# A change to a kernel

A Trainium2 kernel in raw Bass. Each change is traced through the code before it is run; then its result is given, and at the end why.

## The inputs

From the reference program:

~~~python
kernel_name = 'mk_gnn_preln_d1_gnn_r8_93fdd7'
_drawn_inputs = setup_inputs
def setup_inputs(seed: int=0):
    np.random.seed(seed)
    _w = jnp.asarray
    def _rec_inputs():
        import jax
        import jax.numpy as jnp
        _gk = jax.random.key(seed)
        x = -0.000202 + 1 * jax.random.normal(jax.random.fold_in(_gk, 1), (6250, 128), jnp.float32)
        _s = jax.random.randint(jax.random.fold_in(_gk, 2), (100000,), 0, 6250, jnp.int32)
        _d = jax.random.randint(jax.random.fold_in(_gk, 3), (100000,), 0, 6250, jnp.int32)
        _loop = jnp.arange(6250, dtype=jnp.int32)
        src = jnp.concatenate([_s, _d, _loop])
        dst = jnp.concatenate([_d, _s, _loop])
        _o = jnp.argsort(dst, stable=True)
        src = src[_o]
        dst = dst[_o]
        edge_type_3 = jax.random.randint(jax.random.fold_in(_gk, 12), (206250,), 0, 3, jnp.int32)
        node_type_3 = jax.random.randint(jax.random.fold_in(_gk, 13), (6250,), 0, 3, jnp.int32)
        return (x, src, dst, edge_type_3, node_type_3)
    x, src, dst, edge_type_3, node_type_3 = _rec_inputs()
    def _L0_gnn_setup():
        import jax, jax.numpy as jnp
        import numpy as np
        N_NODES = 6250
        N_EDGES = 100000
        D = 128
        T = 3
        NODE_IN = D + T * D
        key = jax.random.key(seed)
        ks = jax.random.split(key, 8)
        scale = 0.05
        return {'node_feature': jax.random.normal(ks[0], (N_NODES, D), jnp.float32), 'W_e': jax.random.normal(ks[1], (T, D, D), jnp.float32) * scale, 'b_e': jnp.zeros((T, D), jnp.float32), 'W_n': jax.random.normal(ks[2], (T, D, NODE_IN), jnp.float32) * scale, 'b_n': jnp.zeros((T, D), jnp.float32), 'edge_src': jax.random.randint(ks[3], (N_EDGES,), 0, N_NODES, jnp.int32), 'edge_dst': jax.random.randint(ks[4], (N_EDGES,), 0, N_NODES, jnp.int32), 'edge_type': jax.random.randint(ks[5], (N_EDGES,), 0, T, jnp.int32), 'node_type': jax.random.randint(ks[6], (N_NODES,), 0, T, jnp.int32)}
    _L0_gnn_all = _L0_gnn_setup()
    _L0_gnn_in = {k: v for k, v in _L0_gnn_all.items() if k in ('W_e', 'b_e', 'W_n', 'b_n')}
    del _L0_gnn_all
    return {'x': x, 'src': src, 'dst': dst, 'edge_type_3': edge_type_3, 'node_type_3': node_type_3, 'L0_gnn_W_e': _L0_gnn_in['W_e'], 'L0_gnn_b_e': _L0_gnn_in['b_e'], 'L0_gnn_W_n': _L0_gnn_in['W_n'], 'L0_gnn_b_n': _L0_gnn_in['b_n']}
def setup_inputs(seed=0):
    import zlib
    import numpy as np
    out = dict(_drawn_inputs(seed))
    spreads = {'L0_gnn_b_e': (0.0, 0.1), 'L0_gnn_b_n': (0.0, 0.1)}
    factors = {}
    for name, (base, spread) in spreads.items():
        noise = np.random.default_rng([zlib.crc32(name.encode()), seed]).standard_normal(out[name].shape)
        drawn = base * np.exp(spread * noise) if base else spread * noise
        out[name] = jnp.asarray(drawn.astype(out[name].dtype))
    for name, factor in factors.items():
        out[name] = (out[name] * factor).astype(out[name].dtype)
    return out
~~~

## The kernel

This version passes the check below. Parts that the changes do not touch are left out, as marked.

~~~python
import concourse.bass as bass
from concourse import mybir
from contextlib import ExitStack
F32 = mybir.dt.float32
I32 = mybir.dt.int32
BF16 = mybir.dt.bfloat16
F16 = mybir.dt.float16
I16 = mybir.dt.int16
ALU = mybir.AluOpType
ACT = mybir.ActivationFunctionType
AX_X = mybir.AxisListType.X
P = 128
T = 3
EPS = 1e-5
TPG = 4
GE = TPG * P
UN = 4
HN = 8
MN = 8
CHUNKS = (8, 24)
XB = 4
DEVIATE = (6, 23)
FAR = 1 << 20
PAD_SRC = 2666666
PAD_TYPE = -T * PAD_SRC
BATCHES = 26
BW = 2
WT = 15
WE = WT * P
LEAD = 12
SLOTS = 5
OFF = (0, 3, 9, 11)
WID = (8, 8, 7, 9)
WS = 9
MID = 9
WG = 20
D_OFF = (0, 4, 9, 13, 17, 21, 25, 29, 33, 36, 40, 44, 47, 51, 55)
D_WID = (9, 9, 7, 7, 7, 7, 6, 6, 6, 8, 8, 7, 9, 9, 9)
D_WS = 9
D_MID = 27
D_AT = (0, 7, 12)
ROUND = 12582912.0
SL = 64
CUT = (0, 10, 20, 29, 39, 47, 56, 64)
UNITS = ((0, 1), (2, 3), (4, 5, 6))
OWN = ((0, 1, 2, 3), (5, 6, 7, 8), (10, 11, 12, 13, 14))
CROSS = (4, 9)
BG = BW * len(UNITS)
HALF = 64
LEFT = 16
HB = 49
HOTS = 3
WIDE = 8
WAKE = 10
MC = 7
SLOPE = 15.5
SLACK = 64
AHEAD = 72
UNIT = 2.0 ** 24
LANE = (1.0, 16.0, 256.0)
FIELD = (0x00F, 0x0F0, 0x700)
DIGS = 4
RING_S = 6
RING_D = 6
def build(nc, x, src, dst, etype, ntype, w_e, b_e, w_n, b_n, out):
    N, D = x.shape
    E = src.shape[0]
    NB = -(-N // P)
    NF = N // P
    NR = N - NF * P
    NR16 = NR // 16 * 16
    G = -(-E // GE)
    GF = E // GE
    ER = E - GF * GE
    TD = T * D
    NW = BATCHES * BW
    E0 = E - NW * WE
    LR = LEAD + NW
    GD = -(-E0 // GE)
    NS = GD
    SF = E0 // GE
    SR = E0 - SF * GE
    PIECES = len(CUT) - 1
    NQ = T * BATCHES
    NP = D // P + T
    PW = 3 * D + 2
    BP = T * MC
    SB_ = 2
    GB = SB_ + 1
    ES = SB_ * GE
    WC = (WT + 1) // 2
    EW = ES + WC * P
    JT = HB * D_WS
    COUNT = (P, GD - P)
    assert D == P and NR and ER and GF == G - 1 and NB == MC * 7 and NB == HB
    assert SF == GD - 1 and SR and LR <= HALF and LR % 16 == 0 and BW * SL <= 128 and max(D_WID) == D_WS and WT % 2 == 1
    assert HB * max(z - a for a, z in zip(CUT, CUT[1:])) <= 512 and CUT[-1] == SL
    assert EW % 4 == 0 and OFF[-1] + WS == WG and D_OFF[-1] + D_WS == SL and JT < 2048
    assert BW * WE * LANE[-1] < UNIT and SLOPE * G * 1.0 <= N and P < GD <= 2 * P
    table = nc.dram_tensor("message_table", [NB * P, TD], F32, kind="Internal").ap()
    table_rows = table.rearrange("n (t d) -> (n t) d", t=T)
    own_hT = nc.dram_tensor("own_hT", [NB, D, P], F32, kind="Internal").ap()
    D0, D1 = 1, NS - 7
    def group_at(s):
        return NS - 1 - s
    DENSE = [("build", k) for k in range(BG)]
# ... lines 107 to 111 left out
    SPLIT = (-1, -1, -1, 0, 0, 1, 1, 2, 2, 3, 3, 4, 4, 5, 5, 6, 6, 7, 7, 8, 8)
    def splits_at(s):
        return [m for m in range(BP) if SPLIT[m] == s]
    EARLY = BG
    SIZE = {"prod": 3, "finish": 9}
    BUILD_SIZE = (2, 2, 3)
    def size(piece):
        kind, i = piece
        return BUILD_SIZE[i % 3] if kind == "build" else SIZE[kind]
# ... lines 121 to 134 left out
    def reach_s(g):
        return (SLOPE * g - SLACK - MID) // P, (SLOPE * g + AHEAD + WG - 1) // P
    def reach_d(w):
        first = SLOPE / TPG * (E0 // P + w * WT)
        return (first - SLACK - D_MID) // P, (first + AHEAD + SL - 1) // P
    def touches(g, i):
        return reach_s(g)[0] <= i <= reach_s(g)[1]
    def wide_touches(w, i):
        return reach_d(w)[0] <= i <= reach_d(w)[1]
# ... lines 144 to 156 left out
    HAND = dealt([])
    for _ in range(6):
        HAND = dealt([f + 1 for f in plan(HAND)[4]])
    PROD_STEP, LAST, READY, ORDER, FIN = plan(HAND)
    def pieces(s):
        return HAND.get(s, [])
    LATE = [j for j in range(NB) if FIN[j] > LAST[NQ - 2] + 2]
    SECOND = LATE[1::2]
    def bank_last(j):
        return max([k for k in range(j) if (k in SECOND) == (j in SECOND)], default=None)
    STEPS = FIN[-1] + 3
    BLOCK_AT = {i: FIN[j] for j, i in enumerate(ORDER)}
    def gone(i, s):
        return i < 0 or i >= NB or BLOCK_AT[i] <= s - 2
    def finished(s):
        return len([f for f in FIN if f <= s - 2])
    def ring_bases():
        base, at, moves, top = int(reach_s(group_at(0))[1]) - RING_S + 1, {}, {}, int(reach_s(group_at(0))[1])
        for s in range(NS):
            low, high = (max(int(v), 0) for v in reach_s(group_at(s)))
            while gone(top, s) and top > high:
                top -= 1
            if low < base:
                new = top - RING_S + 1
                assert new <= low and new < base, (s, low, top, base)
                moves[s] = (base, new, [(i - base, i - new) for i in range(top, base - 1, -1)], (0, base - new))
                base = new
            assert high < base + RING_S
            at[s] = base
        return at, moves
    def wide_bases():
        base, at, moves, first, seen = int(reach_d(0)[0]), {}, {}, int(reach_d(0)[0]), 0
        for b in range(BATCHES):
            s = LAST[b * T] + 2
            low, high = int(reach_d(b * BW)[0]), int(reach_d(b * BW + BW - 1)[1])
            while gone(first, s) and first < low:
                first += 1
            if high >= base + RING_D:
# ... lines 195 to 201 left out
    BASE_S, MOVES_S = ring_bases()
    BASE_D, MOVES_D = wide_bases()
    MOVED_AT = sorted([(s, "s", s) for s in MOVES_S] + [(LAST[b * T] + 2, "d", b) for b in MOVES_D])
    ADD_S, ADD_D, THROUGH, MOVED = [], [], [], {}
    n = 0
    for s in range(STEPS):
# ... lines 208 to 217 left out
        if s < NS:
            n += 1
            ADD_S.append(n)
        THROUGH.append(n)
    def places(j):
        i, step, out, wait = ORDER[j], FIN[j] + 1, [], THROUGH[READY[ORDER[j]]]
        moved = [(kind, k) for s, kind, k in MOVED_AT if s <= step]
        if any(touches(g, i) for g in range(NS)):
            out.append(("s", i - BASE_S[min(step, NS - 1)]))
        if any(wide_touches(w, i) for w in range(NW)):
            out.append(("d", i - BASE_D[max(b for b in range(BATCHES) if b == 0 or LAST[b * T] + 2 <= step)]))
        return out, max([wait] + [MOVED[m] for m in moved])
    def sums_of(s):
        return [q for q in range(NQ) if LAST[q] + 1 == s]
    def turns_of(s):
        return [q for q in range(NQ) if LAST[q] + 1 == s]
    def adds_of(s):
        return [q for q in range(NQ) if LAST[q] + 2 == s]
    def fin_at(s):
        return [j for j in range(NB) if FIN[j] == s]
    SWITCH = min(p for p in range(NQ * MC) if PROD_STEP[p] >= SPLIT[-1] + 3)
    def slot_of(p):
        return p % 2 if p < SWITCH else p % DIGS
    SLOT_USER = [max([o for o in range(max(p - 2 * DIGS, 0), p) if slot_of(o) == slot_of(p)], default=None)
                 for p in range(NQ * MC)]
    LEFT_OVER, COMING = {}, {}
# ... lines 244 to 254 left out
    CHECK = LAST[NQ - 1] + 2
    with ExitStack() as ctx:
        def sb(name, shape, dt=F32):
            return ctx.enter_context(nc.sbuf_tensor(name, shape, dt))
        def sem(name):
            return ctx.enter_context(nc.semaphore(name))
        ring_s = sb("ring_s", [P, T, LEFT + RING_S * P])
        ring_d = sb("ring_d", [P, T, RING_D * P])
        ring = {"s": ring_s[:, :, LEFT:], "d": ring_d[:, :, :]}
        mem = sb("mem", [P, T * NB * PW // 2])
        planes = mem[:, :].bitcast(BF16).rearrange("p (t h w) -> p t h w", t=T, h=NB)
        raw = mem[:, :].rearrange("p (t h w) -> p t h w", t=T, h=NB)[:, :, :, D // 2:D // 2 + D]
        def chunk(m):
            return m // MC, slice(m % MC * MC, (m % MC + 1) * MC)
# ... lines 269 to 271 left out
        def prep(a, k):
            return a[:, k * EW:(k + 1) * EW]
        def near(a):
            return a[:, 0:ES].rearrange("p (b j) -> p b j", b=SB_)
        def far(a):
            return a[:, ES:EW]
        FW = EW - ES
        SPARE_AT = EW + 4 * FW
        EDGES_AT = SPARE_AT + 7 * TD + 8 * P
# ... lines 281 to 289 left out
        AB = HB * BW * SL
        KEPT = [u for own in OWN for u in own]
        JW = HB * sum(D_WID[u] for u in KEPT)
        JAT = {u: HB * sum(D_WID[v] for v in KEPT if v < u) for u in KEPT}
        JB = max(AB, NB * D)
        arena = sb("arena", [P, JB + -(-JW // 2)])
        counts = [arena[:, a * AB // 2:(a + 1) * AB // 2].bitcast(I16).rearrange("p (h c) -> p h c", h=HB)
                  for a in range(2)]
        jhot = arena[:, JB:].bitcast(BF16)
        xb = arena[:, 0:NB * D]
        wn_raw = arena[:, NB * D:NB * D + T * NP * D].rearrange("p (t i) -> p t i", t=T)
        lhot = sb("lhot", [P, len(KEPT), P], BF16)
        jmid = {u: sb(f"jmid{u}", [P, 1, HB * D_WID[u]], BF16) for u in CROSS}
        lmid = {u: sb(f"lmid{u}", [P, 1, P], BF16) for u in CROSS}
        onehot = sb("onehot", [P, 4, TPG, T * WS])
        iota_c = sb("iota_c", [P, 1])
        iota_j = sb("iota_j", [P, HB * D_WS], F16)
        iota_l = sb("iota_l", [P, P], F16)
        ident = sb("ident", [P, P])
# ... lines 309 to 330 left out
        consts_at = 7 * TD + 6 * P
        off_v = spare[:, consts_at:consts_at + WC]
        wid_v = spare[:, consts_at + WC:consts_at + 2 * WC]
        upper = spare[:, consts_at + 2 * WC:consts_at + 2 * WC + 1]
        firsts = spare[:, consts_at + 2 * WC + 1:consts_at + 2 * WC + 4]
        fields = sb("fields", [P, DIGS * MC * P // 2])
        dig = fields[:, :].bitcast(I16).rearrange("p (s h c) -> p s h c", s=DIGS, h=MC)
        dig_f = fields[:, :].bitcast(F16).rearrange("p (s h c) -> p s h c", s=DIGS, h=MC)
        weT = fields[:, 0:TD]
        be_all = fields[:, TD:TD + TD // 2].bitcast(BF16)
        wnT = sb("wnT", [P, NP, TD])
        bn_all = sb("bn_all", [P, TD], BF16)
        ones = sb("ones", [P, P], BF16)
        pick = sb("pick", [3, 2])
        ntT = sb("ntT", [P, NB])
        mask = sb("mask", [P, T, NB])
        stats = sb("stats", [P, 4, 6])
        mv = sb("mv", [P, NB, 2])
        std = sb("std", [P, NB])
        rstd = sb("rstd", [P, NB])
        nbias = sb("nbias", [P, NB])
        eps = sb("eps", [P, 1])
        zero = sb("zero", [P, 1])
        warm = sb("warm", [P, 1])
        work = mem[:, EDGES_AT + 5 * EW:EDGES_AT + 5 * EW + 4 * TD + 12 * D]
        msg = work[:, 0:4 * TD].rearrange("p (s t) -> p s t", s=4)
        more = rows[:, SB_:SLOTS, :, :].rearrange("p s u d -> p (s u d)")
        def msg_at(i):
            s = i % MN
            return msg[:, s, :] if s < UN else more[:, (s - UN) * TD:(s - UN + 1) * TD]
        h = work[:, 4 * TD:4 * TD + 4 * D].rearrange("p (s d) -> p s d", s=4)
        hT = work[:, 4 * TD + 4 * D:4 * TD + 12 * D].rearrange("p (s d) -> p s d", s=HN)
        own = sb("own", [P, 8 * D])
        xr = own[:, 0:4 * D].rearrange("p (s d) -> p s d", s=4)
        hT_own = own[:, 4 * D:8 * D].rearrange("p (s d) -> p s d", s=4)
        rest_of = [m[:, 0:MC * D].rearrange("p (h d) -> p h d", h=MC) for m in (fields[:, MC * D:], own)]
        fb_h_own = fields[:, 0:D]
        fb_hT_own = fields[:, D:2 * D]
        slots = sb("slots", [BW * SL, 2, D])
        seen = mv[:, :, :].rearrange("p h k -> p (h k)")[:, 0:NQ]
        seen_all = sb("seen_all", [BW * SL, 1])
        seen_ok = sb("seen_ok", [1, 2])
        ps = [ctx.enter_context(nc.psum_tensor(f"ps{i}", [P, 512], F32)) for i in range(8)]
        psT = ps[0:2]
        psH = [ps[2], ps[3], ps[6], ps[7]]
        psE = ps[4:6]
        psS = ps[0]
        psI = ps[1]
        psB = ps[2:5]
        psQ = ps[5:7]
        psF = ps[7]
        def sums_bank(j):
            return psQ[(NQ - 2) % 2] if j in SECOND else psF
        edges_in = sem("edges_in")
        x_in = [sem(f"x_in{i}") for i in range(3)]
        we_in = sem("we_in")
        wn_in = sem("wn_in")
        bias_in = sem("bias_in")
        small_in = sem("small_in")
        zeroed = sem("zeroed")
        consts = sem("consts")
        windows = sem("windows")
        lead_ok = sem("lead_ok")
        ident_ok = sem("ident_ok")
        types_ok = sem("types_ok")
        bias_ok = sem("bias_ok")
        pads = sem("pads")
        xpad = sem("xpad")
        dv = sem("dv")
        w_t = sem("w_t")
        w_c = sem("w_c")
        stat = sem("stat")
        var_ok = sem("var_ok")
        std_ok = sem("std_ok")
        norm_ok = sem("norm_ok")
        idx_ok = sem("idx_ok")
        key_ok = sem("key_ok")
        jkey_ok = sem("jkey_ok")
        low_ok = sem("low_ok")
        turn_t = sem("turn_t")
        turn_a = sem("turn_a")
        turn_d = sem("turn_d")
        ok_all = sem("ok_all")
        ctl_ok = sem("ctl_ok")
        acc_zero = sem("acc_zero")
        h_ok = sem("h_ok")
        h_t = sem("h_t")
        hT_ok = sem("hT_ok")
        tab_mm = sem("tab_mm")
        tab_msg = [sem(f"tab_msg{i}") for i in range(UN)]
        tab_out = [sem(f"tab_out{i}") for i in range(MN)]
        landed = [sem(f"landed{i}") for i in range(SLOTS)]
        hot_ok = sem("hot_ok")
        grp_mm = sem("grp_mm")
        acc_add = sem("acc_add")
        m_in = [sem(f"m_in{i}") for i in range(MC)]
        m_top = sem("m_top")
        m_rest = sem("m_rest")
        m_mid = sem("m_mid")
        m_low = sem("m_low")
# ... lines 431 to 434 left out
        d_build = sem("d_build")
        d_count = sem("d_count")
        d_prod = sem("d_prod")
        d_sum = sem("d_sum")
# ... lines 439 to 469 left out
        ROWS_OUT = [16 * len(range(s, NB, MN)) for s in range(MN)]
        SETS = "AAAAAADDDADAADADA"
        IDX, LOW, KEY, PAIR, OK, TYP = 4, 6, 7, 9, 15, 16
        TURN_AT = (22, 24, 26, 28, 30, 32, 34, 36, 41, 42, 43, 44, 45, 46, 47)
        SHARED = 35
        ZEROED = [(one, t, a) for one in (ring_s, ring_d) for t in range(T) for a in range(0, one.shape[2], GE)]
        EDGE_LOADS = 3 * 6 + 4
        G16 = (SF - P) // 16 * 16
        CUTS = (0,) + CHUNKS + (NB,)
        X_PARTS = -(-(NF - CHUNKS[1]) // XB)
        def blk(i):
            return slice(i * D, (i + 1) * D)
        def act_has(i):
            return i % 2 == 0 or i < SHARED
        def wide_keys(to, m):
            n = 2 * TPG
            b = (m - PAIR) // 3
            return (to[:, :, b * n:(b + 1) * n].rearrange("p w (c h) -> p c h w", h=2),
                    psE[m % 2][:, :].rearrange("p (c h w) -> p c h w", h=2, w=HALF)[:, :, :, LEAD:LR])
        def bank_of(i, p):
            return i // 3 * PIECES + p
        def set_sem(m):
            e = SETS[m]
            return turn_a if e == "A" else turn_d, SETS[:m + 1].count(e)
        block = ctx.enter_context(nc.Block())
        @block.sync
        def _(sp):
            def load_x_rows(a, b, c):
                sp.dma_start(xb[:, a * D:b * D],
                             x[a * P:b * P, :].rearrange("(b p) d -> p b d", p=P)).then_inc(x_in[c], 16)
            arrays = ((e_src, src), (e_typ, etype), (e_dst, dst))
            def first_groups(to, e0):
                sp.dma_start(near(to)[0:P, 0, :], e0[0:P * GE]
                             .rearrange("(r j) -> r j", j=GE)).then_inc(edges_in, 16)
            def more_groups(to, e0):
                sp.dma_start(near(to)[0:G16, 1, :], e0[P * GE:(P + G16) * GE]
                             .rearrange("(r j) -> r j", j=GE)).then_inc(edges_in, 16)
            def last_groups(to, e0):
                sp.dma_start(near(to)[G16:SF - P, 1, :], e0[(P + G16) * GE:SF * GE]
                             .rearrange("(r j) -> r j", j=GE)).then_inc(edges_in, 16)
                sp.dma_start(near(to)[SF - P:GD - P, 1, 0:SR], e0[SF * GE:E0]
                             .rearrange("(r j) -> r j", r=1)).then_inc(edges_in, 16)
            def dense_tiles(e0):
                return e0[E0 - LEAD * WE:E].rearrange("(w u j) -> w u j", u=WT, j=P)
            def dense_rows(to, e0):
                here = far(to).rearrange("p (c j) -> p c j", j=P)
                for h in range(2):
                    sp.dma_start(here[h * HALF:h * HALF + LR, 0:WC - h, :],
                                 dense_tiles(e0)[:, h:WT:2, :]).then_inc(edges_in, 16)
# ... lines 519 to 550 left out
            def load_planes(m):
                if m >= MC:
                    sp.wait_ge(m_top, m - MC + 1)
                t, at = chunk(m)
                sp.dma_start(raw[:, t, at, :], table[at.start * P:at.stop * P, t * D:(t + 1) * D]
                             .rearrange("(h p) d -> p h d", p=P)).then_inc(m_in[m % MC], 16)
            def load_x(j):
                i = ORDER[j]
                if j >= 4:
                    sp.wait_ge(o_st[j % 4], 16 * (j // 4))
                n = min(P, N - i * P)
                sp.dma_start(xr[0:n, j % 4, :], x[i * P:i * P + n, :]).then_inc(x_ld[j % 4], 16)
                sp.dma_start(hT_own[:, j % 4, :], own_hT[i, :, :]).then_inc(hT_ld[j % 4], 16)
            def store(j):
                i = ORDER[j]
                sp.wait_ge(fin_ok, j + 1)
                n = min(P, N - i * P)
                sp.dma_start(out[i * P:i * P + n, :], xr[0:n, j % 4, :]).then_inc(o_st[j % 4], 16)
# ... lines 569 to 582 left out
        def _(pool):
# ... lines 584 to 594 left out
            pool.iota(bound[:, SB_:GB], [[0, 1]], base=E0 // P - LEAD * WT, channel_multiplier=WT,
                      allow_small_or_imprecise_dtypes=True).then_inc(consts, 1)
            pool.iota(iota_j[:, :], [[1, HB * D_WS]], base=1, channel_multiplier=0,
                      allow_small_or_imprecise_dtypes=True).then_inc(consts, 1)
            pool.iota(iota_l[:, :], [[1, P]], base=1, channel_multiplier=0,
# ... lines 600 to 638 left out
        def _(pe):
            n = [0]
            def weight(a):
                if n[0] >= 2:
                    pe.wait_ge(w_c, n[0] - 1)
                pe.transpose(psT[n[0] % 2][:, 0:P], a, ident[:, :]).then_inc(w_t, 1)
                n[0] += 1
            pe.wait_ge(consts, 6)
            for k in range(WAKE):
                pe.matmul(psE[k % 2][:, 0:HB * WIDE], iota_l[:, :], iota_j[:, 0:HB * WIDE], start=True, stop=True)
            pe.wait_ge(ident_ok, 1)
            pe.wait_ge(we_in, 16)
            for t in range(T):
                weight(we_raw[:, t, :])
            def tr(i):
                pe.wait_ge(h_ok, i + 1)
                pe.transpose(psT[i % 2][:, 0:P], h[:, i % UN, :], ident[:, :]).then_inc(h_t, 1)
            def mm(i):
# ... lines 657 to 667 left out
                pe.matmul(psH[s][:, 0:TD], hT[:, i % HN, :], weT[:, :], start=False, stop=True).then_inc(tab_mm, 1)
            def turn(m, n, cols):
                if m >= 2:
                    pe.wait_ge(*set_sem(m - 2))
                for u in range(n):
                    t = pe.transpose(psE[m % 2][:, u * P:(u + 1) * P], cols(u), ident[:, :])
                t.then_inc(turn_t, 1)
            def row(m, n, col):
                pe.wait_ge(*set_sem(m - 2))
                for b in range(n):
                    t = pe.matmul(psE[m % 2][0:1, b * P:(b + 1) * P], col(b), ident[:, :], start=True, stop=True)
                t.then_inc(turn_t, 1)
            def part(u):
                return slice(u * P, (u + 1) * P)
            pe.wait_ge(w_c, n[0])
            tr(0)
            for i in range(NB):
                if i + 1 < NB:
                    tr(i + 1)
                mm(i)
                if i in TURN_AT:
                    m = TURN_AT.index(i)
                    if m < IDX:
                        if m == 0:
                            pe.wait_ge(wn_in, 16)
                        turn(m, T, lambda t: wn_raw[:, t, m * D:(m + 1) * D])
                    elif m < LOW:
                        if m == IDX:
                            pe.wait_ge(idx_ok, 1)
                        turn(m, TPG, lambda u: e_idx[:, m - IDX, part(u)])
                    elif m < KEY:
                        pe.wait_ge(low_ok, 1)
                        row(m, GB, lambda b: lo[:, b:b + 1])
                    elif m < PAIR:
                        if m == KEY:
                            pe.wait_ge(key_ok, 1)
                        turn(m, TPG, lambda u: near(e_key)[:, m - KEY, part(u)])
                    else:
                        if m == PAIR:
                            pe.wait_ge(jkey_ok, 1)
                        b, a = divmod(m - PAIR, 3)
                        turn(m, TPG, lambda u: e_jlo[:, a, part(TPG * b + u)])
            pe.wait_ge(ok_all, 1)
            row(OK, 1, lambda b: all_ok[:, 0:1])
            pe.wait_ge(types_ok, 1)
            turn(TYP, 1, lambda t: nt_f)
            for k in range(UN):
                pe.wait_ge(tab_msg[k], len(range(k, NB, UN)))
            pe.wait_ge(*set_sem(OK))
            pe.wait_ge(*set_sem(TYP))
            def gathered(s):
                pe.wait_ge(landed[s % SLOTS], 16 * TPG * (s // SLOTS + 1))
                pe.wait_ge(hot_ok, s + 1)
                if s >= 1:
                    pe.wait_ge(acc_add, ADD_S[s - 1])
                to = psS[:, 0:T * WG].rearrange("p (t w) -> p t w", t=T)
                for u in range(TPG):
                    m = pe.matmul(to[:, :, OFF[u]:OFF[u] + WS], rows[:, s % SLOTS, u, :],
                                  onehot[:, s % 4, u, :].rearrange("p (t w) -> p t w", t=T),
                                  start=(u == 0), stop=(u == TPG - 1), skip_group_check=True)
                m.then_inc(grp_mm, 1)
            def hots(i, u):
                if u in CROSS:
                    return lmid[u][:, 0, :], jmid[u][:, 0, :]
                return lhot[:, KEPT.index(u), :], jhot[:, JAT[u]:JAT[u] + HB * D_WID[u]]
            def count(i):
                pe.wait_ge(dhot_ok, i + 1)
                for p in UNITS[i % 3]:
                    m = bank_of(i, p)
                    if m >= 3:
                        pe.wait_ge(d_count, m - 2)
                    low, high = CUT[p], CUT[p + 1]
                    tiles = [u for u in range(WT) if D_OFF[u] < high and D_OFF[u] + D_WID[u] > low]
                    for u in tiles:
                        a, z = max(D_OFF[u], low), min(D_OFF[u] + D_WID[u], high)
                        rows_hot, cols_hot = hots(i, u)
                        t = pe.matmul(psB[m % 3][:, HB * (a - low):HB * (z - low)], rows_hot,
                                      cols_hot[:, HB * (a - D_OFF[u]):HB * (z - D_OFF[u])],
                                      start=(u == tiles[0]), stop=(u == tiles[-1]), skip_group_check=True)
                    t.then_inc(d_build, 1)
            def product(i):
                q, c = divmod(i, MC)
                t = q % T
                if c == 0 and q >= 2:
                    pe.wait_ge(acc_add, ADD_D[q - 2])
                if i < BP:
                    pe.wait_ge(m_low, i + 1)
                pe.wait_ge(dig_ok, i + 1)
                for e in range(MC):
                    m = pe.matmul(psQ[q % 2][0:BW * SL, 0:3 * D + 1], dig_f[:, slot_of(i), e, :],
                                  planes[:, t, c * MC + e, 0:3 * D + 1], start=(c + e == 0),
                                  stop=(c == MC - 1 and e == MC - 1))
                m.then_inc(d_prod, 1)
            def turn_slots(q):
                pe.wait_ge(d_sum, q + 1)
                pe.transpose(psQ[q % 2][:, 3 * D:3 * D + BW * SL], slots[:, q % 2, :],
                             ident[0:BW * SL, 0:BW * SL]).then_inc(d_turn, 1)
            def finish(j):
                pe.wait_ge(hT_ld[j % 4], 16 * (j // 4 + 1))
                to = sums_bank(j)
                if bank_last(j) is not None:
                    pe.wait_ge(fin_ok, bank_last(j) + 1)
                if j in SECOND:
                    pe.wait_ge(acc_add, ADD_D[NQ - 2])
                pe.matmul(to[:, 0:TD], ones[:, :], bn_all[:, :], start=True, stop=False)
                pe.matmul(to[:, 0:TD], hT_own[:, j % 4, :], wnT[:, 0, :], start=False, stop=False)
                held, count = places(j)
                pe.wait_ge(acc_add, count)
                for k, (kind, at) in enumerate(held):
                    for t in range(T):
                        m = pe.matmul(to[:, 0:TD], ring[kind][:, t, at * P:(at + 1) * P], wnT[:, 1 + t, :],
                                      start=False, stop=(k == len(held) - 1 and t == T - 1))
                m.then_inc(fin_mm, 1)
            for kind, i in DENSE[0:EARLY]:
                count(i)
            for s in range(STEPS):
                if s < NS:
                    gathered(s)
                for j in fin_at(s - 1):
                    finish(j)
                for kind, i in pieces(s)[:2]:
                    if kind == "build":
                        count(i)
                    else:
                        product(i)
# ... lines 793 to 799 left out
                if s == CHECK + 1:
                    pe.wait_ge(d_count, BATCHES * BW * PIECES)
                    pe.wait_ge(seen_in, 1)
                    pe.matmul(psB[0][0:1, 0:P], seen_all[:, 0:1], ident[:, :], start=True, stop=True).then_inc(seen_t, 1)
            pe.wait_ge(ctl_ok, 1)
            rest = pe.value_load(flag[0:1, 0:1], min_val=0, max_val=1)
            with pe.If(rest > 0):
                turns = pe.alloc_register("turns")
                pe.reg_mov(turns, 16 * TPG)
                with pe.Fori(0, G) as r:
                    pe.wait_ge(fb_land, pe.snap(turns, min_val=1))
                    pe.reg_add(turns, turns, 16 * TPG)
                    with pe.Fori(0, NB) as k:
                        pe.wait_ge(fb_hot, r * NB + (k + 1))
                        for u in range(TPG):
                            m = pe.matmul(psS[:, 0:TD], rows[:, 0, u, :], fb_one[:, u, :],
                                          start=(u == 0), stop=(u == TPG - 1))
                        m.then_inc(fb_mm, 1)
# ... lines 818 to 828 left out
        def _(act):
# ... lines 830 to 836 left out
            def weight(o, a):
                act.wait_ge(w_t, n[0] + 1)
                act.copy(o, psT[n[0] % 2][:, 0:a]).then_inc(w_c, 1)
                n[0] += 1
            def deviations(c):
                a, b = CUTS[c], CUTS[c + 1]
                act.wait_ge(var_ok, c + 1)
                act.activation(std[:, a:b], mv[:, a:b, 1], ACT.Sqrt, bias=eps[:, 0:1]).then_inc(std_ok, 1)
            def norm(i):
                act.activation(h[:, i % UN, :], xb[:, blk(i)], ACT.Relu, scale=rstd[:, i:i + 1],
                               bias=nbias[:, i:i + 1]).then_inc(h_ok, 1)
            def copy_t(i):
                act.wait_ge(h_t, i + 1)
                if i >= HN:
                    act.wait_ge(tab_mm, i - HN + 1)
                    act.wait_ge(hT_out[i % HN], 16 * (i // HN))
                act.copy(hT[:, i % HN, :], psT[i % 2][:, 0:P]).then_inc(hT_ok, 1)
            def relu(i):
                act.wait_ge(tab_mm, i + 1)
                if i >= MN:
                    act.wait_ge(tab_out[i % MN], 16 * (i // MN))
                act.activation(msg_at(i), psH[i % UN][:, 0:TD], ACT.Relu).then_inc(tab_msg[i % UN], 1)
            def take(m):
                act.wait_ge(turn_t, m + 1)
                if m < IDX:
                    act.copy(wnT[:, m, :], psE[m % 2][:, 0:TD]).then_inc(turn_a, 1)
                    return
                if m < LOW:
                    b = m - IDX
                    act.copy(idx[:, b * P:b * P + COUNT[b], :].rearrange("p g u -> p u g"),
                             psE[m % 2][:, :].rearrange("p (u g) -> p u g", u=TPG)[:, :, 0:COUNT[b]]).then_inc(turn_a, 1)
                    return
                act.copy(*wide_keys(wkey if (m - PAIR) % 3 else jkey, m)).then_inc(turn_a, 1)
            act.wait_ge(zeroed, 2)
            act.activation(warm[:, :], eps[:, 0:1], ACT.Sqrt, bias=zero[:, 0:1])
            deviations(0)
            for t in range(T):
                weight(weT[:, t * D:(t + 1) * D], P)
            act.wait_ge(norm_ok, 1)
            norm(0)
            for i in range(NB):
                if i + 1 < NB:
                    if i + 1 in DEVIATE:
                        deviations(DEVIATE.index(i + 1) + 1)
                    if i + 1 in CHUNKS:
                        act.wait_ge(norm_ok, CHUNKS.index(i + 1) + 2)
                    norm(i + 1)
                copy_t(i)
                if i >= 1 and act_has(i - 1):
                    relu(i - 1)
                if i - 1 in TURN_AT and SETS[TURN_AT.index(i - 1)] == "A":
                    take(TURN_AT.index(i - 1))
            relu(NB - 1)
            act.wait_ge(turn_t, TYP + 1)
            act.copy(ntT[:, :], psE[TYP % 2][:, 0:NB]).then_inc(turn_a, 1)
            def counted(i):
                q, k = divmod(i, BG)
                if k == 0 and q >= 2:
                    act.wait_ge(dig_ok, (q - 1) * BP)
                for p in UNITS[i % 3]:
                    m, n = bank_of(i, p), CUT[p + 1] - CUT[p]
                    a = k // 3 * SL + CUT[p]
                    act.wait_ge(d_build, m + 1)
                    act.copy(counts[q % 2][:, :, a:a + n],
                             psB[m % 3][:, 0:HB * n].rearrange("p (w h) -> p h w", w=n)).then_inc(d_count, 1)
            def plane_top(m):
                t, at = chunk(m)
                act.wait_ge(m_in[m % MC], 16 * (m // MC + 1))
                act.copy(planes[:, t, at, 0:D], raw[:, t, at, :]).then_inc(m_top, 1)
            def plane_mid(m):
                t, at = chunk(m)
                act.wait_ge(m_rest, m + 1)
                act.copy(planes[:, t, at, D:2 * D], rest_of[m % 2]).then_inc(m_mid, 1)
            for i in range(3):
                counted(i)
            plane_top(0)
            counted(3)
            plane_top(1)
            plane_mid(0)
            plane_top(2)
            counted(4)
            plane_mid(1)
            counted(5)
            plane_mid(2)
            act.wait_ge(turn_d, SETS[:OK + 1].count("D"))
            for s in range(STEPS):
                if s > 0:
                    for m in splits_at(s - 1):
                        plane_mid(m)
                for kind, i in pieces(s):
                    if kind == "build":
                        counted(i)
                for m in splits_at(s):
                    plane_top(m)
            act.wait_ge(ctl_ok, 1)
            rest = act.value_load(flag[0:1, 0:1], min_val=0, max_val=1)
            with act.If(rest > 0):
                act.wait_ge(d_prod, NQ * MC)
                for a in range(4):
                    act.wait_ge(o_st[a], 16 * len(range(a, NB, 4)))
                edges = (src, etype, dst)
                with act.Fori(0, GF) as r:
                    act.wait_ge(fb_free, r + 1)
                    for a in range(3):
                        act.dma_start(fb_raw[:, a, :].unsqueeze(1), edges[a][0:GF * GE].rearrange("(g p u) -> p g u", u=TPG, p=P)
                                      [:, bass.ds(r, 1), :]).then_inc(fb_in, 16)
                act.wait_ge(fb_free, GF + 2)
                for a in range(3):
                    m = ER // TPG
                    act.dma_start(fb_raw[0:m, a, :], edges[a][GF * GE:GF * GE + m * TPG]
                                  .rearrange("(p u) -> p u", u=TPG)).then_inc(fb_in, 16)
                    act.dma_start(fb_raw[m:m + 1, a, 0:ER % TPG], edges[a][GF * GE + m * TPG:E]
                                  .rearrange("(p u) -> p u", p=1)).then_inc(fb_in, 16)
                act.wait_ge(fb_add, G * NB)
                def again(i, n, at):
                    act.wait_ge(fb_row, i + 1)
                    act.dma_start(xr[0:n, 0, :], x[at, :]).then_inc(fb_x, 16)
                    act.wait_ge(fb_x, i * 16 + 16)
                    act.activation(fb_h_own, xr[:, 0, :], ACT.Relu, scale=rstd[:, bass.ds(i, 1)],
                                   bias=nbias[:, bass.ds(i, 1)]).then_inc(fb_h, 1)
                    act.copy(fb_stage[:, :, :], nodes[:, :, bass.ds(i * P, P)])
                    act.wait_ge(fb_t, i + 1)
                    act.copy(fb_hT_own, psF[:, TD:TD + P]).then_inc(fb_hT, 1)
                    act.wait_ge(fb_row, i + 2)
                    act.dma_start(out[at, :], xr[0:n, 0, :]).then_inc(fb_out, 16)
                    act.wait_ge(fb_out, i * 16 + 16)
# ... lines 963 to 966 left out
        def _(dve):
            c = [0]
            def link(ins):
                c[0] += 1
                ins.then_inc(dv, 1)
                dve.wait_ge(dv, c[0])
# ... lines 973 to 994 left out
            link(dve.tensor_tensor(bound[:, SB_:GB], bound[:, SB_:GB], upper[:, :], ALU.subtract))
            def three_rows(b, to):
                part, top = bias_p, bias_h
                left = bias[b]
                for k in range(2):
                    link(dve.tensor_copy(top[:, k, :], left))
                    link(dve.scalar_tensor_tensor(out=part[:, k, :], in0=top[:, k, :], scalar=pick[:, k:k + 1], in1=left,
                                                  op0=ALU.mult, op1=ALU.add))
                    left = part[:, k, :]
                return dve.tensor_copy(to, left)
            def sums(i):
                dve.bn_stats(stats[:, i % 4, :], xb[:, blk(i)]).then_inc(stat, 1)
            def moments(i):
                dve.wait_ge(stat, i + 1)
                return dve.bn_aggr(mv[:, i, :], stats[:, i % 4, :])
            def chunk_stats(a, b, whole=True):
                sums(a)
                for i in range(a, b):
                    if i + 1 < b:
                        sums(i + 1)
                    m = moments(i)
                if whole:
                    m.then_inc(var_ok, 1)
            def inverses(k):
                a, b = CUTS[k], CUTS[k + 1]
                dve.wait_ge(std_ok, k + 1)
                link(dve.reciprocal(rstd[:, a:b], std[:, a:b]))
                dve.scalar_tensor_tensor(out=nbias[:, a:b], in0=mv[:, a:b, 0], scalar=-1.0, in1=rstd[:, a:b],
                                         op0=ALU.mult, op1=ALU.mult).then_inc(norm_ok, 1)
            def relu(i):
                dve.wait_ge(tab_mm, i + 1)
                if i >= MN:
                    dve.wait_ge(tab_out[i % MN], 16 * (i // MN))
                dve.tensor_scalar(msg_at(i), psH[i % UN][:, 0:TD], 0.0, None, ALU.max).then_inc(tab_msg[i % UN], 1)
# ... lines 1029 to 1036 left out
            def parts(a, u):
                return near(a)[:, :, u * P:(u + 1) * P]
            def tile(a, u):
                return far(a)[:, u * P:(u + 1) * P]
            def level(a):
                return a[:, 0:SB_].unsqueeze(2)
# ... lines 1043 to 1072 left out
            def unsigned(a):
                return a.bitcast(mybir.dt.uint32)
# ... lines 1075 to 1090 left out
            dve.tensor_scalar(e_jlo[:, 2, :].bitcast(I32), far(e_typ), 2.0 ** 25, 127 * 2.0 ** 23, ALU.mult, ALU.add)
            link(dve.scalar_tensor_tensor(out=e_jlo[:, 0, :], in0=far(e_rel), scalar=float(HB), in1=e_hi,
                                          op0=ALU.mult, op1=ALU.add))
            link(dve.scalar_tensor_tensor(out=e_jlo[:, 0, :], in0=e_jlo[:, 0, :], scalar=1.0,
# ... lines 1095 to 1100 left out
            def hot(s):
                if s >= 4:
                    dve.wait_ge(grp_mm, s - 3)
                dve.tensor_tensor(onehot[:, s % 4, :, :], iota_b, key[:, group_at(s), :].unsqueeze(2).to_broadcast(shape),
                                  ALU.is_equal).then_inc(hot_ok, 1)
            def dense_hot(i):
                b, k = divmod(i, BG)
                w, kind = b * BW + k // 3, k % 3
                if i >= 3:
                    o = i - 3 if kind == 2 else i - 2
                    dve.wait_ge(d_build, bank_of(o, UNITS[o % 3][-1]) + 1)
                def column_hot(to, u):
                    dve.tensor_scalar(to, iota_j[:, 0:HB * D_WID[u]], jkey[:, w, u:u + 1], wkey[:, w, u:u + 1],
                                      ALU.is_equal, ALU.mult)
                numbers = iota_l[:, :] if i < 2 else iota_n
                for u in OWN[kind]:
                    column_hot(jhot[:, JAT[u]:JAT[u] + HB * D_WID[u]], u)
                if kind < 2:
                    u = CROSS[kind]
# ... lines 1120 to 1125 left out
                dve.tensor_tensor(lhot[:, at:at + n, :], numbers.unsqueeze(1).to_broadcast(full),
                                  lkey[:, w, u:u + n].unsqueeze(2).to_broadcast(full),
                                  ALU.is_equal).then_inc(dhot_ok, 1)
            def taken(m, to, n):
                dve.wait_ge(turn_t, m + 1)
                return to.rearrange("p g u -> p u g"), psE[m % 2][:, :].rearrange("p (u g) -> p u g", u=TPG)[:, :, 0:n]
            def take_low():
                dve.wait_ge(turn_t, LOW + 1)
                got = psE[LOW % 2]
                for base in sorted(set(BASE_S.values())):
                    here = [group_at(s) for s in range(NS) if BASE_S[s] == base]
                    m = dve.tensor_scalar(col_s[:, min(here):max(here) + 1], got[0:1, min(here):max(here) + 1],
                                          float(LEFT - P * base), 0.0, ALU.add, ALU.max)
                wide = got[0:1, SB_ * P + LEAD:SB_ * P + LR].rearrange("p (b k) -> p b k", k=BW)
                for base in sorted(set(BASE_D.values())):
# ... lines 1141 to 1144 left out
                dve.wait_ge(turn_d, 1)
                dve.tensor_scalar(col_s[:, 0:GD], col_s[:, 0:GD], float(LEFT + RING_S * P - WG), None, ALU.min)
                link(dve.tensor_scalar(col_d[:, :, 0:BW], col_d[:, :, 0:BW], float(RING_D * P - SL), None, ALU.min))
            def take_key(b):
                dve.tensor_copy(*taken(KEY + b, key[:, b * P:b * P + COUNT[b], :], COUNT[b])).then_inc(turn_d, 1)
            def take_low_bits(b):
                m = PAIR + 3 * b + 1
                dve.wait_ge(turn_t, m + 1)
                to, got = wide_keys(lkey, m)
                dve.tensor_scalar(to, got, 1.0, None, ALU.add).then_inc(turn_d, 1)
            relu(SHARED)
            take_low()
# ... lines 1157 to 1162 left out
            link(dve.tensor_reduce(all_ok[:, :], e_ok, AX_X, ALU.min))
            dve.sem_inc(ok_all, 1)
            relu(SHARED + 8)
            take_low_bits(0)
            dve.wait_ge(turn_a, 1)
            own_w = wnT[:, 0, :].rearrange("p (t o) -> p t o", t=T)
            dve.tensor_tensor(own_w, own_w, ident[:, :].unsqueeze(1).to_broadcast([P, T, D]), ALU.add)
            dve.wait_ge(small_in, 32)
            dve.tensor_copy(nt_f, nt_raw).then_inc(types_ok, 1)
            relu(SHARED + 10)
            dve.wait_ge(turn_a, SETS[:PAIR + 3].count("A"))
            dve.wait_ge(turn_d, SETS[:PAIR + 2].count("D"))
            dense_hot(0)
            relu(SHARED + 12)
            take_low_bits(1)
            dve.wait_ge(turn_a, SETS[:PAIR + 6].count("A"))
            dve.wait_ge(turn_d, SETS[:PAIR + 5].count("D"))
            dense_hot(1)
            assert SHARED + 12 == NB - 2
            dve.wait_ge(turn_t, OK + 1)
            link(dve.tensor_reduce(rest_row[:, :], psE[OK % 2][0:1, 0:P], AX_X, ALU.min))
            dve.sem_inc(turn_d, 1)
            cols = [dve.alloc_register(f"col{k}") for k in range(4)]
            dense_cols = [dve.alloc_register(f"dense_col{k}") for k in range(4)]
            def at_col(reg, width, most):
                return bass.ds(dve.snap(reg, min_val=0, max_val=most), width)
            def add_to(there, sums_, count):
                if count > 1:
                    dve.wait_ge(acc_add, count - 1)
                dve.tensor_tensor(there, sums_, there, ALU.add).then_inc(acc_add, 1)
            def add_scaled(there, sums_, scale, count):
                if count > 1:
                    dve.wait_ge(acc_add, count - 1)
                dve.scalar_tensor_tensor(out=there, in0=sums_, scalar=scale, in1=there,
                                         op0=ALU.mult, op1=ALU.add).then_inc(acc_add, 1)
            def shift(one, move, step, count):
                steps_, (a, n) = move[2], move[3]
                dve.wait_ge(fin_mm, finished(step))
                for k, (was, now) in enumerate(steps_):
                    dve.wait_ge(acc_add, count - len(steps_) - 1 + k)
                    dve.tensor_copy(one[:, :, now * P:(now + 1) * P], one[:, :, was * P:(was + 1) * P]).then_inc(acc_add, 1)
                dve.wait_ge(acc_add, count - 1)
                dve.memset(one[:, :, a * P:(a + n) * P], 0.0).then_inc(acc_add, 1)
            def add(s):
                g = group_at(s)
                if s == 0 or g % 4 == 3:
                    dve.load(cols, col_s[0:1, g - g % 4:g - g % 4 + 4])
                dve.wait_ge(grp_mm, s + 1)
                add_to(ring_s[:, :, at_col(cols[g % 4], WG, LEFT + RING_S * P - WG)], psS[:, 0:T * WG].rearrange("p (t w) -> p t w", t=T), ADD_S[s])
            def dense_add(q):
                b, t = divmod(q, T)
                if t == 0:
                    if b in MOVES_D:
                        shift(ring["d"], MOVES_D[b], LAST[q] + 2, MOVED["d", b])
                    dve.load(dense_cols, col_d[0:1, b, :])
                dve.wait_ge(d_turn, q + 1)
                for k in range(BW):
                    add_scaled(ring_d[:, t, at_col(dense_cols[k], SL, RING_D * P - SL)],
                               psQ[q % 2][:, 3 * D + k * SL:3 * D + (k + 1) * SL], UNIT / LANE[t], ADD_D[q] - BW + k + 1)
            def digits(p):
                q, c = divmod(p, MC)
                b, t = divmod(q, T)
                if p % BP == 0:
                    dve.wait_ge(d_count, BW * PIECES * (b + 1))
                if SLOT_USER[p] is not None:
                    dve.wait_ge(d_prod, SLOT_USER[p] + 1)
                if p == SWITCH:
                    dve.wait_ge(m_low, BP)
                dve.tensor_scalar(dig[:, slot_of(p), :, :], counts[b % 2][:, c * MC:(c + 1) * MC, :], FIELD[t], None,
                                  ALU.bitwise_and).then_inc(dig_ok, 1)
            def all_seen():
                dve.wait_ge(d_sum, NQ)
                link(dve.tensor_reduce(seen_all[:, :], seen[:, :], AX_X, ALU.add))
                dve.sem_inc(seen_in, 1)
            def judge():
                dve.wait_ge(seen_t, 1)
                link(dve.tensor_reduce(seen_ok[:, 0:1], psB[0][0:1, 0:P], AX_X, ALU.add))
                link(dve.scalar_tensor_tensor(out=seen_ok[:, 1:2], in0=seen_ok[:, 0:1], scalar=float(NW * WE),
                                              in1=rest_row[:, :], op0=ALU.is_equal, op1=ALU.mult))
                dve.tensor_scalar(flag[:, 0:1], seen_ok[:, 1:2], -1.0, 1.0, ALU.mult, ALU.add).then_inc(ctl_ok, 1)
            def dense_sum(q):
                dve.wait_ge(d_prod, (q + 1) * MC)
                if q >= 2:
                    dve.wait_ge(d_turn, q - 1)
                dve.tensor_scalar(seen[:, q:q + 1], psQ[q % 2][0:BW * SL, 3 * D:3 * D + 1], UNIT / LANE[q % T], None, ALU.mult)
                dve.tensor_reduce(slots[:, q % 2, :], psQ[q % 2][0:BW * SL, 0:3 * D].rearrange("p (v d) -> p d v", v=3),
                                  AX_X, ALU.add).then_inc(d_sum, 1)
            def plane_rest(m):
                t, at = chunk(m)
                dve.wait_ge(m_top, m + 1)
                if m >= 2:
                    dve.wait_ge(m_low, m - 1)
                dve.tensor_tensor(rest_of[m % 2], raw[:, t, at, :], planes[:, t, at, 0:D], ALU.subtract).then_inc(m_rest, 1)
            def plane_low(m):
                t, at = chunk(m)
                dve.wait_ge(m_mid, m + 1)
                dve.tensor_tensor(planes[:, t, at, 2 * D:3 * D], rest_of[m % 2], planes[:, t, at, D:2 * D],
                                  ALU.subtract).then_inc(m_low, 1)
            def finish(j):
                i = ORDER[j]
                dve.wait_ge(x_ld[j % 4], 16 * (j // 4 + 1))
                dve.wait_ge(fin_mm, j + 1)
                for t in range(T):
                    if t:
                        dve.wait_ge(fin_part, (T - 1) * j + t)
                    dve.scalar_tensor_tensor(out=xr[:, j % 4, :], in0=sums_bank(j)[:, t * D:(t + 1) * D], scalar=mask[:, t, i:i + 1],
                                             in1=xr[:, j % 4, :], op0=ALU.mult, op1=ALU.add).then_inc(
                                                 fin_part if t < T - 1 else fin_ok, 1)
# ... lines 1271 to 1324 left out
            with dve.If(rest > 0):
# ... lines 1326 to 1329 left out
                def rest_group(r):
# ... lines 1331 to 1339 left out
                    with dve.Fori(0, NB) as k:
# ... lines 1341 to 1345 left out
                        there = nodes[:, :, bass.ds(k * P, P)]
                        dve.tensor_tensor(there, psS[:, 0:TD].rearrange("p (n t) -> p t n", t=T), there,
                                          ALU.add).then_inc(fb_add, 1)
                        dve.wait_ge(fb_add, r * NB + (k + 1))
# ... lines 1350 to 1371 left out
_INS = ["x", "src", "dst", "edge_type_3", "node_type_3", "L0_gnn_W_e", "L0_gnn_b_e", "L0_gnn_W_n", "L0_gnn_b_n"]
def kernel(**inputs):
# ... lines 1374 to 1379 left out
    for name in _INS:
        a = _np.ascontiguousarray(inputs[name])
        arrays[f"in_{name}_dram"] = a
        args.append(nc.dram_tensor(f"in_{name}_dram", a.shape, _mybir.dt.from_np(a.dtype), kind="ExternalInput").ap())
    shape = _np.shape(inputs["x"])
    out = nc.dram_tensor("out_dram", shape, _mybir.dt.float32, kind="ExternalOutput").ap()
# ... lines 1386 to 1389 left out
~~~

## The check

Each version is built for the chip and then run in the instruction-level simulator with its race detector on. The run must end, and the outputs must be finite and agree with the reference within bounds. A version can fail by a data race, a semaphore race, a deadlock, NaN or inf, wrong values, a read of memory that it has not written, or a refusal by the build. The simulator fills memory that was never written with NaN and refuses most reads of bytes that still belong to an earlier tile.

## Change 1, to the kernel above

~~~diff
--- before.py
+++ after.py
@@ -379,6 +379,8 @@
         psB = ps[2:5]
         psQ = ps[5:7]
         psF = ps[7]
+        def group_sums(s):
+            return psS[:, s % 2 * P:s % 2 * P + T * WG].rearrange("p (t w) -> p t w", t=T)
         def sums_bank(j):
             return psQ[(NQ - 2) % 2] if j in SECOND else psF
         edges_in = sem("edges_in")
@@ -718,9 +720,9 @@
             def gathered(s):
                 pe.wait_ge(landed[s % SLOTS], 16 * TPG * (s // SLOTS + 1))
                 pe.wait_ge(hot_ok, s + 1)
-                if s >= 1:
-                    pe.wait_ge(acc_add, ADD_S[s - 1])
-                to = psS[:, 0:T * WG].rearrange("p (t w) -> p t w", t=T)
+                if s >= 2:
+                    pe.wait_ge(acc_add, ADD_S[s - 2])
+                to = group_sums(s)
                 for u in range(TPG):
                     m = pe.matmul(to[:, :, OFF[u]:OFF[u] + WS], rows[:, s % SLOTS, u, :],
                                   onehot[:, s % 4, u, :].rearrange("p (t w) -> p t w", t=T),
@@ -1208,7 +1210,7 @@
                 if s == 0 or g % 4 == 3:
                     dve.load(cols, col_s[0:1, g - g % 4:g - g % 4 + 4])
                 dve.wait_ge(grp_mm, s + 1)
-                add_to(ring_s[:, :, at_col(cols[g % 4], WG, LEFT + RING_S * P - WG)], psS[:, 0:T * WG].rearrange("p (t w) -> p t w", t=T), ADD_S[s])
+                add_to(ring_s[:, :, at_col(cols[g % 4], WG, LEFT + RING_S * P - WG)], group_sums(s), ADD_S[s])
             def dense_add(q):
                 b, t = divmod(q, T)
                 if t == 0:
~~~

### Trace

1. The hunks, in order.
 - Hunk 1 adds `group_sums(s)`, a view of `psS` (`ps[0]`, one 2 KiB bank) at fp32 columns `s % 2 * P` to `s % 2 * P + T * WG`, that is 0:60 or 128:188.
 - Hunk 2, PE `gathered(s)`: the wait on `acc_add` goes from `ADD_S[s - 1]` for s >= 1 to `ADD_S[s - 2]` for s >= 2, and the output becomes `group_sums(s)`.
 - Hunk 3, DVE `add(s)`: the source of `add_to` becomes `group_sums(s)`.

2. Shapes. `T * WG` is 3*20 = 60, and `rearrange("p (t w) -> p t w", t=T)` gives [128, 3, 20]. `OFF[3] + WS` = 11+9 = 20 = WG. The largest column is 188 of 512. Python precedence reads `s % 2 * P` as `(s % 2) * P`, so 0 or 128. The slices are legal, and the reader and the writer use the same s. Addressing closes.

3. Which bank holds the halves? `psS = ps[0]`, and each `ps{i}` is [P, 512] F32 = 2048 bytes, exactly one bank. So both halves lie in the same bank and the same four quadrants. The buffers are two, the bank is one.

4. Accumulation flags. Four matmuls per group, `start=(u == 0)`. The start of group s+1 clears the written bits of the whole bank, columns of group s included. Does that hurt group s? PE issues all four matmuls of s before those of s+1, and the Trainium skill (PSUM) says matmuls land in issue order, with only bits cleared and data kept. Group s is complete by then, so its sums survive. Within a group, u=0 writes window columns 0:9 per t, u=1 writes 3:12, u=2 9:18, u=3 11:20; bits set or clear behave as before. Values close.

5. What did the removed wait order? In the old code, trip s=1 waited for `acc_add >= ADD_S[0]`, the increment of DVE's `add_to` for group 0, which reads psS. So PE never wrote bank 0 while DVE read it.

6. Now by hand, s=0: PE waits `landed[0]`, `hot_ok >= 1`, writes columns 0:60, `grp_mm` = 1. s=1: waits `landed[1]` and `hot_ok >= 2`; no `acc_add` wait. It writes 128:188 of bank 0. Meanwhile DVE `add(0)` waits `grp_mm >= 1` and reads columns 0:60 of bank 0. Do any other waits order these two?

7. Candidate: `hot_ok >= s + 1`. DVE issues `hot(s)`; if hot(1) came after add(0) in DVE order, with completion, it would close the gap. But `onehot` has four slots and `hot(s)` waits `grp_mm, s - 3`, which is meant for hots running ahead; the constant `HOTS = 3` points to hot(s+3) being issued around add(s). The DVE step loop is in left-out lines, so its exact order is not visible. With any lead of one or more, hot(s+1) precedes add(s), and the wait does not order them.

8. Candidate: `landed`. Gathers use SLOTS = 5 row slots, and a slot's reuse depends on the group's matmul, five back, not on add(s-1). That gives no order against add(0) for s=1.

9. Candidate: the PE work between gathered(s) and gathered(s+1): `finish(j)` for `fin_at(s - 1)`, and pieces of the step. A `product` waits `dig_ok`, a DVE increment, and `count` waits `dhot_ok`. If DVE issues those after add(s), their wait might order that step, but only at steps that have such a piece and that placement. `product` at c == 0 waits `acc_add, ADD_D[q - 2]`, which is sparse. Nothing shows this for every one of about 200 steps (NS = GD, between 129 and 256).

10. Middle trip, s=50: PE waits `acc_add >= ADD_S[48]`, so add(48) is done, while add(49) may be reading columns 128:188 of bank 0 as PE writes 0:60 of it. The last trip, NS-1, is alike. Byte overlap is absent: s and s-2 share a half, and `ADD_S[s - 2]` closes that reuse.

11. Is different bytes in one bank enough? The Trainium skill (PSUM) states that TensorE writing and VectorE reading one bank x quadrant at once raises a collision, at disjoint columns as well, and that guarding goes by bank. The check lists a PSUM bank conflict among the races.

12. Deadlock? The new wait is weaker than the old one on a monotone counter, so no new cycle appears. Semaphore counts are unchanged.

13. The other users of ps[0], `psT` before and the fallback after, keep their own waits: PE waits `tab_msg` for every block before gathered(0), and psT's copies precede these. These close.

14. Weighing: values, shapes and counts hold; the one fault is PE writing a half of bank 0 while DVE's add of the previous group reads the other half, unordered at s=1 and nearly every later trip. Only the unseen placement of `hot` could order them, and the four-slot onehot argues against it. The forecast is a bank conflict reported as a data race.

Verdict before the run: it fails with a data race (chance of passing: 10 in 100).

### Result

The version failed with a data race.

~~~text
PsumBankConflict: PSUM bank conflict (core 0): DVE READ(ps0) and the earlier PE WRITE(ps0) both use PSUM bank 0, partitions 0-31, and nothing orders them: the earlier instruction is PE instruction #273 and engine DVE is only synchronized with PE instructions through #269.
Prior Instruction I-3845 :  PE Matmult out=[dt.float32@ps0_set+139:[[512, 128], [20, 3], [1, 9]]] in=[dt.float32@onehot_set+189:[[432, 128], [1, 27]], dt.float32@rows_set+896:[[2560, 128], [1, 128]]] start_tensor_calc=False stop_tensor_calc=True tile_size=(128, 128) tile_position=(0, 0)  update:S[grp_mm]++1
Current Instruction I-13838 : DVE TensorTensor out=[dt.float32@ring_s_set:R[DVE_tmp_13841][[2352, 128], [784, 3], [1, 20]]] in=[dt.float32@ps0_set:[[512, 128], [1, 60]], dt.float32@ring_s_set:R[DVE_tmp_13841][[2352, 128], [784, 3], [1, 20]]] op=AluOpType.add  update:S[acc_add]++1
~~~

## Trying a fix

Steps 3, 6 and 11 found it: PE #273 writes `ps0_set+139` (128 + `OFF[3]`), the last matmul of group 1, while DVE reads `ps0_set` columns 0:60 for group 0, synchronized only through #269. A repair must put alternate groups in two banks; `psI` is the printed spare.

~~~diff
--- before.py
+++ after.py
@@ -381,5 +381,5 @@
         psF = ps[7]
         def group_sums(s):
-            return psS[:, s % 2 * P:s % 2 * P + T * WG].rearrange("p (t w) -> p t w", t=T)
+            return (psS, psI)[s % 2][:, 0:T * WG].rearrange("p (t w) -> p t w", t=T)
         def sums_bank(j):
             return psQ[(NQ - 2) % 2] if j in SECOND else psF
~~~

Even groups now use `ps[0]` and odd ones `ps[1]`, so PE writes one bank while DVE reads the other, and `ADD_S[s - 2]` guards reuse of each. No PSUM is added. Earlier `psT` use of `ps[1]` likely ends before `gathered(0)`, as for `ps[0]`. The main risk is a left-out use of `psI` during the step loop; no printed line shows one. Semaphore counts stay as they are, so a pass is likely. Chance of passing: 87 in 100.

The patched version failed with a data race.

~~~text
PsumBankConflict: PSUM bank conflict (core 0): DVE READ(ps1) and the earlier PE WRITE(ps1) both use PSUM bank 1, partitions 0-31, and nothing orders them: the earlier instruction is PE instruction #273 and engine DVE is only synchronized with PE instructions through #265. Two engines may not access one 2048-byte PSUM bank within the same 32-partition quadrant at the same time, reads included and whether or not their bytes overlap (here partitions 0-127 on PE and 0-127 on DVE): the bank is one single-ported RAM per partition and the hardware does not arbitrate. On trn2 the NEFF runs to completion and NRT reports TRAINIUM_NC_ERROR_TYPE_PSUM_COLLISION (NRT_EXEC_COMPLETED_WITH_ERR, code 1004), a colliding read can return corrupted data and a colliding Activation or DVE write is mostly dropped; measured for every pairing of a PE write, an Activation read or write and a DVE read or write in one block, clean across quadrants and across banks. Order the two with a semaphore wait, or put them on different banks. (neuron-cc's scheduler fences such pairs, in a pass concourse does not run; Tile 
~~~

### A second try, on top of the first

The first try fell short: `ps0` is gone from the message, but `ps1` is no spare. DVE reads it while synchronized only through #265, and #273 is group 1's last matmul. `add(1)` waits `grp_mm >= 2`, which covers #273, so the reader is another, unprinted use of `psI`; likely it holds constants such as `iota_n`, read all through the steps. The message is cut before its instructions. Every bank is then owned: `psQ` and `psF` carry products and finishes, and a `psB` bank has 490 of 512 columns in use. A repair that gives the odd groups a bank of their own has to free one. `count` uses three `psB` banks by `m % 3`, and two suffice once reuse waits for bank m - 2's copy, `d_count >= m - 1`. That frees `psB[2]` for odd groups; both sides of the counts must switch together.

~~~diff
--- before.py
+++ after.py
@@ -381,5 +381,5 @@
         psF = ps[7]
         def group_sums(s):
-            return (psS, psI)[s % 2][:, 0:T * WG].rearrange("p (t w) -> p t w", t=T)
+            return (psS, psB[2])[s % 2][:, 0:T * WG].rearrange("p (t w) -> p t w", t=T)
         def sums_bank(j):
             return psQ[(NQ - 2) % 2] if j in SECOND else psF
@@ -737,6 +737,6 @@
                 for p in UNITS[i % 3]:
                     m = bank_of(i, p)
-                    if m >= 3:
-                        pe.wait_ge(d_count, m - 2)
+                    if m >= 2:
+                        pe.wait_ge(d_count, m - 1)
                     low, high = CUT[p], CUT[p + 1]
                     tiles = [u for u in range(WT) if D_OFF[u] < high and D_OFF[u] + D_WID[u] > low]
@@ -744,5 +744,5 @@
                         a, z = max(D_OFF[u], low), min(D_OFF[u] + D_WID[u], high)
                         rows_hot, cols_hot = hots(i, u)
-                        t = pe.matmul(psB[m % 3][:, HB * (a - low):HB * (z - low)], rows_hot,
+                        t = pe.matmul(psB[m % 2][:, HB * (a - low):HB * (z - low)], rows_hot,
                                       cols_hot[:, HB * (a - D_OFF[u]):HB * (z - D_OFF[u])],
                                       start=(u == tiles[0]), stop=(u == tiles[-1]), skip_group_check=True)
@@ -901,5 +901,5 @@
                     act.wait_ge(d_build, m + 1)
                     act.copy(counts[q % 2][:, :, a:a + n],
-                             psB[m % 3][:, 0:HB * n].rearrange("p (w h) -> p h w", w=n)).then_inc(d_count, 1)
+                             psB[m % 2][:, 0:HB * n].rearrange("p (w h) -> p h w", w=n)).then_inc(d_count, 1)
             def plane_top(m):
                 t, at = chunk(m)
~~~

Groups alternate between `ps[0]` and `ps[4]`, counts between `ps[2]` and `ps[3]`, each reuse guarded by `acc_add` or `d_count`. Earlier `psE` users of `ps[4]` end before `gathered(0)`. The new risk is a deadlock: the third piece of a `count` now needs ACT's copy of its first, behind `plane_mid` and DVE's `plane_rest`, whose unprinted order matters. A left-out user of `psB[2]` is less likely. No likely DVE order closes a cycle, so a pass is more likely than not. Chance of passing: 77 in 100.

The patched version passed the check.

The run confirms that bank 0 and bank 1 no longer conflict, and that neither the feared deadlock nor a conflict with an unprinted user of `psB[2]` arises in this check; whether left-out lines use that bank at all is not shown. It was not run on a chip. The patch cures the fault. It gives up the third count bank, so PE waits for ACT's copies one bank sooner. The first try's "`psI` is the printed spare" was a guess at left-out lines, and false. What `psI` holds remains a guess. The first try's "A repair must put alternate groups in two banks" is too wide: restoring `ADD_S[s - 1]` would also order the reported pair, but would undo the change.

## Why change 1 failed

The deciding rule, in the message of the first try and in the Trainium skill (PSUM): two engines on one bank and quadrant collide even at disjoint columns, so guarding goes by bank. Before the change, `pe.wait_ge(acc_add, ADD_S[s - 1])` kept PE out of the bank until the previous group's add had read it.

A run on a chip would be harmed if the two overlap: the skill page reports `PSUM_COLLISION` and wrong read data. Not run there.

The trace in hindsight. The forecast was right. Step 11 decided it, with steps 3 and 6. One sentence of step 11 is false: the check as printed names data races and semaphore races and does not list a PSUM bank conflict; it is the result that shows the conflict counted as a data race.

Step 7 leaned on the name `HOTS = 3` for a DVE order in left-out lines, and step 8 on slot reuse whose gather code is left out. The result settles both doubts for the reported pair: neither `hot_ok` nor `landed` ordered it. Step 4's claim that group 0's sums survive the next start agrees with the skill page, but no run tested it: the first stopped before testing values, and the patched version puts neighbouring groups in separate banks.

To carry over. When a change double-buffers a PSUM result and loosens the wait on its reader, check that the two halves lie in different banks (or different 32-partition quadrants), since unordered accesses to disjoint columns of one bank and quadrant still conflict between TensorE and VectorE. Check too that every other user of the second bank on another engine is ordered against the new accesses.
